# A change to a kernel

A Trainium2 kernel in raw Bass. Each change is traced through the code before it is run; then its result is given, and at the end why.

## The inputs

From the reference program:

~~~python
kernel_name = 'mk_adaln_ffn_d4_seqx_r4_18e123'
~~~

The reference program's inputs, by name, type and shape:

~~~text
x: float32 [8, 512, 256]
cond_1024: float32 [8, 256]
L0_cond_Wz: float32 [512, 256]
L0_cond_bz: float32 [256]
L0_cond_Wr: float32 [512, 256]
L0_cond_br: float32 [256]
L0_cond_Wh: float32 [512, 256]
L0_cond_bh: float32 [256]
L0_cond_Wp: float32 [256, 256]
L0_cond_bp: float32 [256]
L0_ffn_gate_w: float32 [256, 8]
L0_ffn_gate_b: float32 [8]
L0_ffn_w1: float32 [8, 256, 1024]
L0_ffn_b1: float32 [8, 1024]
L0_ffn_w2: float32 [8, 1024, 256]
L0_ffn_b2: float32 [8, 256]
L1_cond_router_W: float32 [512, 8]
L1_cond_router_bias: float32 [8]
L1_cond_w1: float32 [256, 512]
L1_cond_w3: float32 [256, 512]
L1_cond_w2: float32 [512, 256]
L1_cond_W1e: float32 [8, 256, 256]
L1_cond_W2e: float32 [8, 256, 256]
L1_ffn_w1: float32 [8, 256, 128]
L1_ffn_b1: float32 [8, 128]
L1_ffn_w2: float32 [8, 128, 256]
L1_ffn_b2: float32 [8, 256]
L1_ffn_centroids: float32 [8, 256]
L1_ffn_w_route: float32 [8, 256]
L2_cond_conv_b: float32 [256]
L2_cond_Wp: float32 [256, 128]
L2_cond_bp: float32 [128]
L2_cond_Ws: float32 [256, 64]
L2_cond_bs: float32 [64]
L2_cond_A_log: float32 [64]
L2_cond_dt_log: float32 [64]
L2_cond_Wo: float32 [64, 256]
L2_cond_bo: float32 [256]
L2_ffn_wf: float32 [256, 256]
L2_ffn_uf: float32 [256, 256]
L2_ffn_bf: float32 [256]
L2_ffn_wi: float32 [256, 256]
L2_ffn_ui: float32 [256, 256]
L2_ffn_bi: float32 [256]
L2_ffn_wc: float32 [256, 256]
L2_ffn_uc: float32 [256, 256]
L2_ffn_bc: float32 [256]
L2_ffn_wo: float32 [256, 256]
L2_ffn_uo: float32 [256, 256]
L2_ffn_bo: float32 [256]
L2_ffn_in_c: float32 [256]
L3_cond_weight: float32 [256, 256]
L3_ffn_w_router: float32 [256]
L3_ffn_W1: float32 [256, 1024]
L3_ffn_b1: float32 [1024]
L3_ffn_W2: float32 [1024, 256]
L3_ffn_b2: float32 [256]
~~~

## The kernel

This version passes the check below. Parts that the changes do not touch are left out, as marked.

~~~python
from contextlib import ExitStack
import numpy as np
import concourse.bass as bass
from concourse import mybir
F32 = mybir.dt.float32
F16 = mybir.dt.float16
U32 = mybir.dt.uint32
ALU = mybir.AluOpType
ACT = mybir.ActivationFunctionType
AX_X = mybir.AxisListType.X
P = 128
B, T, D = 8, 512, 256
KD = D // P
NTOK = B * T
STEPS = 16
TURNS = T // STEPS
CHUNK = 4
HSCALE = 256.0
WSCALE = 256.0
GSCALE = HSCALE * WSCALE
E = 8
RING = 4
TILE = 512
NTILE = NTOK // TILE
NSUB = TILE // P
# ... lines 26 to 29 left out
NBLK = NTOK // P
# ... lines 31 to 33 left out
NMAX = NTOK // ET
SIDE = (NET - NET // 2, NET // 2)
MW = 16
RW = MW + D
# ... lines 38 to 40 left out
GRING = 4
TOPK3 = T // 2
NS = 64
def build_program(nc, t, out):
    ctx = ExitStack()
    with ctx:
        def sb(name, shape, dt=F32):
            return ctx.enter_context(nc.sbuf_tensor(name, shape, dt))
        def sem(name):
            return ctx.enter_context(nc.semaphore(name))
        XT = sb("XT", [P, KD, NTOK])
        HT = sb("HT", [P, KD, NTOK])
        WA = sb("WA", [P, 8192])
        WB = sb("WB", [P, 11264])
        GB = sb("GB", [P, 8192])
        ident = sb("ident", [P, P])
        ones = sb("ones", [P, P])
        RL = 17
        row_ops = sb("row_ops", [RL, 4 * D])
# ... lines 60 to 66 stand in the diff
        part_row = sb("part_row", [2, 2])
        hid = sb("hid", [P, RING, TILE])
        hidf = hid[:].rearrange("p r c -> p (r c)")
# ... lines 70 to 75 left out
        XW = 2 * ES * RW
# ... lines 77 to 82 left out
        row_out0 = GB[:, 5120:5120 + GRING * 2 * RW].rearrange("p (n c d) -> p n c d", n=GRING, c=2)
        row_out1 = GB[:, 2816:2816 + 2 * NSUB * 2 * RW].rearrange("p (n s c d) -> p n s c d", n=2, s=NSUB, c=2)
        ZW = E * 2 * RW
        zeros = WA[:, 0:ZW]
# ... lines 87 to 89 left out
        bias_unit = WA[0:2, ZW + 3072:ZW + 3072 + STEPS * B // 2].bitcast(F16)
        strict = sb("strict", [P, P])
        gk = sb("gk", [P, 2, NBLK])
        slots = sb("slots", [P, 2, NBLK], U32)
# ... lines 94 to 187 left out
        beats = GB[:, 1536:2560].bitcast(F16).rearrange("p (s c) -> p s c", s=NSUB)
        ties = GB[:, 2560:2816].bitcast(F16).rearrange("p (s c) -> p s c", s=NSUB)
        first_row = GB[:, 2816:2820]
        rank = GB[:, 2820:2824]
        pick = GB[:, 2824:2828]
        xrow3 = WA[:, 0:1024].rearrange("p (n s d) -> p n s d", n=2, s=ES)
        hrow = WA[:, 5120:6144].rearrange("p (n d) -> p n d", n=GRING)
        b3_row = WA[:, 3648:3904]
        back = GB[:].rearrange("p (b d) -> p b d", d=D)
# ... lines 197 to 199 left out
        gdram = nc.dram_tensor("gates", [NTILE, E, TILE], F32, kind="Internal").ap()
        unscale = sb("unscale", [P, STEPS // 2, KD, B])
        hist = GB[:, 8192 - STEPS * 2 * KD * B:8192].rearrange("p (s j) -> p s j", s=STEPS)
        odd = lambda x: x.rearrange("p (j two) -> p j two", two=2)[:, :, 1]
        even = lambda x: x.rearrange("p (j two) -> p j two", two=2)[:, :, 0]
        entry = sb("entry", [P, KD * B])
# ... lines 206 to 212 left out
        keep = sb("keep", [P, KD * B])
        mix_times = sb("mix_times", [P, 2 * KD * B])
# ... lines 215 to 226 stand in the diff
        rh_part, rh_full = sem("rh_part"), sem("rh_full")
        h_part, h_full = sem("h_part"), sem("h_full")
        e_part, e_full = sem("e_part"), sem("e_full")
        keep_ready, mix_ready = sem("keep_ready"), sem("mix_ready")
        hist_copied = sem("hist_copied")
        vc, ac = sem("vector_link"), sem("scalar_link")
        prefer_ready = sem("prefer_ready")
# ... lines 234 to 243 left out
        moved = [sem(f"rows_moved{i}") for i in range(GRING)]
# ... lines 245 to 284 left out
        MOVED = 32 * NBLK // GRING
        SENT = NSUB * 2 * 16
        ROWS3 = 2 * NET
        BLK3 = 2 * NBLK
        TURNED3 = NBLK + 2 * NTILE
# ... lines 290 to 292 left out
        def cols(j, n=TILE):
            return bass.ds(j * TILE, n)
        def cols_of(b):
            return bass.ds(b * P, P)
        class Link:
            def __init__(self, eng, link_sem):
                self.eng, self.sem, self.n = eng, link_sem, 0
            def __call__(self, ins):
# ... lines 301 to 326 stand in the diff
                one = bass.ds(e, 1)
                sp.dma_start(w0_up[i], t["L0_ffn_w1"].rearrange("e (k p) f -> p e k f", p=P)[:, one]).then_inc(w0_loaded[i], 16)
# ... lines 329 to 345 left out
            for i, (name, n) in enumerate((("L2_cond_A_log", NS), ("L2_cond_dt_log", NS), ("L2_cond_bp", 2 * NS), ("L2_cond_bs", NS))):
                column(small_all[0:n, i:i + 1], col(name, 0, n)).then_inc(w2s_loaded, 16)
            for g, name in enumerate(("bf", "bi", "bc", "bo")):
# ... lines 349 to 352 left out
            sp.wait_ge(prefer_ready, 2 * E + 7)
            for dst, name in ((wsh1, "w1"), (wsh3, "w3"), (wsh2, "w2")):
                sp.dma_start(dst, t["L1_cond_" + name].rearrange("(k p) f -> p k f", p=P)).then_inc(w1_loaded, 16)
            for l in range(2):
                chunks = xg[l][0:E * CAP].rearrange("(e c p n) d -> c p e (n d)", e=E, p=P, n=2)
                for c in range(NMAX):
                    sp.dma_start(chunks[c], zeros.rearrange("p (e q) -> p e q", e=E)).then_inc(xg_zeroed[l], 16)
                sp.dma_start(xg[l][E * CAP:].rearrange("(p n) d -> p (n d)", p=P), zeros[:, 0:2 * RW]).then_inc(xg_zeroed[l], 16)
            for c in range(2):
                sp.dma_start(picked_out.rearrange("(c p n) d -> c p (n d)", c=2, p=P)[c], zeros[:, 0:NTOK // 2 * D // P]).then_inc(xg_zeroed[1], 16)
            def load_rows(l, i, n):
                at = sp.value_load(etab[0:1, 1, bass.ds(n, 1)], min_val=0, max_val=E * NMAX)
                sp.dma_start(xrow[:, i], xg[l].rearrange("(n s p) d -> p n s d", p=P, s=ES)[:, bass.ds(at, 1)]).then_inc(xrow_loaded[i], 16)
# ... lines 366 to 444 left out
            def store_batch(j):
                sp.wait_ge(out_rows, j + 1)
                for k in range(KD):
                    sp.dma_start(orows[:, j, k], HT[:, k, j * TILE:(j + 1) * TILE]).then_inc(stored, 16)
            for j in range(B):
                for q in range(GRING):
# ... lines 451 to 456 left out
            for j in range(B - 4, B):
                store_batch(j)
# ... lines 459 to 466 stand in the diff
            nc.gpsimd.iota(dest_row[:], [[P, NBLK], [NTOK, 2]], base=YFIRST, channel_multiplier=1,
                           allow_small_or_imprecise_dtypes=True).then_inc(const_ready, 1)
            nc.gpsimd.iota(dest_turn[:], [[STEPS, NBLK], [NTOK, 2]], base=YFIRST, channel_multiplier=0,
                           allow_small_or_imprecise_dtypes=True).then_inc(const_ready, 1)
            nc.gpsimd.iota(dest_first[:], [[-B, 1 + STEPS]], base=B, channel_multiplier=1,
                           allow_small_or_imprecise_dtypes=True).then_inc(const_ready, 1)
            nc.gpsimd.iota(pad_row[:], [[ET, NET], [P, ES]], base=0, channel_multiplier=1,
                           allow_small_or_imprecise_dtypes=True).then_inc(const_ready, 1)
            nc.gpsimd.iota(tile_no[:], [[1, NET]], base=0, channel_multiplier=0,
# ... lines 476 to 485 stand in the diff
                nc.gpsimd.memset(region[:, e:e + 1], float(e * CAP)).then_inc(prefer_ready, 1)
            nc.gpsimd.memset(unscale[:], 1.0 / HSCALE).then_inc(prefer_ready, 1)
# ... lines 488 to 503 stand in the diff
                pool.wait_ge(row_ready, b + 1)
                for c in range(2):
                    nc.gpsimd.indirect_dma_start(xg[0], bass.IndirectOffsetOnAxis(ap=slots[:, c, b:b + 1], axis=0),
                                                 row_out0[:, q, c], None).then_inc(moved[q], 16)
            def history(it, half):
                n = STEPS // 2
                made = hist[:, half * n:(half + 1) * n].rearrange("p s (k b two) -> p s k b two", k=KD, two=2)[:, :, :, :, 1]
                if it >= 2:
# ... lines 512 to 519 stand in the diff
                if it == GRING + 1:
                    pool.wait_ge(xg_zeroed[0], ZEROED[0])
                    for b in range(GRING - 1):
                        scatter_block(b)
                if it > GRING:
                    scatter_block(it - 2)
                for half in range(2):
                    history(it, half)
            for b in range(TURNS - 2, NBLK):
                scatter_block(b)
            def store_tile(l, n, x):
# ... lines 531 to 534 left out
                for s in range(ES):
                    nc.gpsimd.indirect_dma_start(yg, bass.IndirectOffsetOnAxis(ap=y_dest[:, x, s:s + 1], axis=0),
# ... lines 537 to 542 left out
            for j in range(NTILE):
                pool.wait_ge(slots_ready, NBLK + j + 1)
                for s in range(NSUB):
                    pool.wait_ge(row_ready, NBLK + j * NSUB + s + 1)
# ... lines 547 to 551 left out
            nc.gpsimd.memset(ssm_y1[NS:NS + 1], 1.0).then_inc(prefer_ready, 1)
            pool.sem_inc(o2_added, 4)
            with pool.Fori(0, NTILE // 2) as j2:
                for i in range(2):
                    for m in range(KD):
                        n = j2 * 4 + i * 2 + m
                        pool.wait_ge(o2_tanh, n + 1)
                        x_t = XT[:, m, cols(j2 * 2 + i)]
                        nc.gpsimd.tensor_tensor(x_t, x_t, y2[:, i, m], ALU.add).then_inc(o2_added, 1)
            pool.wait_ge(o2_added, 2 * B + 4)
            for b in range(NBLK):
                pool.wait_ge(ranked, b // NSUB + 1)
                pool.wait_ge(row_ready, BLK3 + b // 2 + 1)
                nc.gpsimd.indirect_dma_start(picked_rows, bass.IndirectOffsetOnAxis(ap=slots[:, 0, b:b + 1], axis=0),
                                             hrow[:, b % GRING], None).then_inc(moved[b % GRING], 16)
            picked = picked_out.rearrange("(b n s p) d -> p b n s d", b=B, s=ES, p=P)
            for j in range(B):
# ... lines 569 to 571 left out
                for b in range(j * NSUB, (j + 1) * NSUB):
                    nc.gpsimd.indirect_dma_start(back[:, b], None, picked_out,
                                                 bass.IndirectOffsetOnAxis(ap=slots[:, 0, b:b + 1], axis=0)
# ... lines 575 to 585 stand in the diff
                return x[:].rearrange("p (k b) -> p k b", k=KD)
            def both(x):
                return x.rearrange("p (a d) -> p a d", a=1).to_broadcast([P, 2, D])
            def block_rows(b, bank):
                q = b % GRING
                act.wait_ge(row_psum, b + 1)
                if b >= GRING:
                    act.wait_ge(moved[q], 32 * (b // GRING))
                nc.scalar.copy(row_out0[:, q, :, MW:], both(bank)).then_inc(row_ready, 1)
# ... lines 595 to 600 stand in the diff
                    act.wait_ge(r_psum, n)
                    nc.scalar.activation(flat(gate_r), gate_in(r_bank, s), ACT.Tanh, scale=0.5 / GSCALE).then_inc(r_ready, 1)
                    act.wait_ge(z_psum, n)
# ... lines 604 to 609 stand in the diff
                        block_gate(it - 1)
                    if (s + 1) % CHUNK == 0:
                        q = s // CHUNK
                        act.wait_ge(p_psum, it * (STEPS // CHUNK) + q + 1)
                        pin = p_bank[:, 0:KD * (STEPS // CHUNK) * B].rearrange("p (m c) -> p m c", m=KD)
                        nc.scalar.activation(flat(entry), pin[:, :, q * B:(q + 1) * B], ACT.Tanh, scale=1.0 / GSCALE).then_inc(p_ready, 1)
            for it in range(TURNS):
                gru_turn(it, *banks[it % 2 * 4:it % 2 * 4 + 4])
            block_rows(NBLK - 1, banks[1][:, 0:D])
            block_gate(NBLK - 1)
            link = Link(act, ac)
            def hidden(S, n, count, func, bias, done):
                act.wait_ge(S["up_psum"], count + 1)
                act.wait_ge(S["hid_used"], count + 1)
                nc.scalar.activation(hid[:, n], banks[n][:], func, bias=bias).then_inc(S[done], 1)
# ... lines 625 to 627 left out
            act.sem_inc(ffn[0]["hid_ready"], RING)
# ... lines 629 to 646 left out
            def rows_out(j, s):
                act.wait_ge(row_psum, NBLK + 2 * j + s // 2 + 1)
                if j >= 2:
                    act.wait_ge(sent[j % 2], j // 2 * SENT)
                nc.scalar.copy(row_out1[:, j % 2, s, :, MW:], both(banks[6][:, s % 2 * D:(s % 2 + 1) * D])).then_inc(row_ready, 1)
            def score_tanh(j):
                act.wait_ge(score_in, NBLK + j + 1)
# ... lines 654 to 671 left out
            def copy_up(i, expert):
                nc.scalar.copy(w1_up[i], w1e[:, expert]).then_inc(up_copied, 1)
            def copy_down(i, expert):
                nc.scalar.copy(w1_down[i], w2e[:, expert]).then_inc(down_copied, 1)
# ... lines 676 to 699 left out
            def square(j):
                act.wait_ge(x_added, NTILE + j + 1)
                if j:
                    act.wait_ge(logit_psum, NBLK + NTILE + j)
# ... lines 704 to 706 left out
            def logits_copy(j):
                act.wait_ge(logit_psum, NBLK + NTILE + j + 1)
                if j:
                    act.wait_ge(logit_turned, j)
                nc.scalar.copy(gate_logitT, banks[7][0:RL]).then_inc(logitT_ready, 1)
# ... lines 712 to 717 left out
            def gates_copy(j):
# ... lines 719 to 721 left out
                nc.scalar.copy(gT[:, j % 2], banks[6][0:NSUB * E, 0:P]).then_inc(gT_ready, 1)
# ... lines 723 to 752 left out
            nc.scalar.activation(small2[:, 5:7], small2[:, 5:7], ACT.Ln, bias=1.0).then_inc(softplus_log, 1)
            for g in range(4):
                act.wait_ge(wz_psum, g + 1)
                nc.scalar.copy(wz[:, g], banks[g][0:NS + 1, 0:D]).then_inc(wz_ready, 1)
            for h in range(2):
                for j in range(h * HB, (h + 1) * HB):
                    c = slice(j * TILE, (j + 1) * TILE)
                    bank = banks[j % 4 * 2]
                    act.wait_ge(p2_psum, j * 2 + 1)
                    nc.scalar.activation(ssm_b[:, c], bank[0:NS], ACT.Identity, bias=small_all[0:NS, 2:3]).then_inc(ssm_taken[0], 1)
                    nc.scalar.activation(ssm_c[:, c], bank[NS:2 * NS], ACT.Tanh, bias=small_all[NS:2 * NS, 2:3]).then_inc(ssm_taken[0], 1)
# ... lines 764 to 767 left out
                nc.scalar.activation(ssm[:, c], ssm[:, c], ACT.Ln, bias=1.0).then_inc(softplus_log, 1)
            act.wait_ge(cell_ready, 2)
            act.sem_inc(gate2_ready, 6)
# ... lines 771 to 778 left out
            for m in range(KD):
                act.wait_ge(cpart_psum, m + 1)
                nc.scalar.activation(cpart[:, m], banks[6 + m][:], ACT.Identity, bias=gb2[:, 3, m:m + 1]).then_inc(cpart_ready, 1)
# ... lines 782 to 789 left out
            act.sem_inc(c3_ready, 2)
            with act.Fori(0, B // 4) as j4:
                for j, m in ((j4 * 4 + x, m) for x in range(4) for m in range(KD)):
                    act.wait_ge(c3_psum, j * 2 + m + 1 + 4)
                    nc.scalar.activation(HT[:, m, cols(j)], banks[m][:], ACT.Identity, scale=d3[:, m, bass.ds(j, 1)]).then_inc(c3_ready, 1)
            def take_scores(j):
# ... lines 796 to 798 left out
                nc.scalar.copy(srow[:, j % 2], banks[6][:]).then_inc(s3_row, 1)
            take_scores(0)
            for j in range(B):
# ... lines 802 to 807 left out
                for h in range(2):
# ... lines 809 to 812 left out
                    nc.scalar.copy(hrow[:, 2 * h:2 * h + 2].rearrange("p n d -> p (n d)"), banks[h][:]).then_inc(row_ready, 1)
                for k in range(KD):
                    act.wait_ge(base_psum, 2 * j + k + 1)
                    nc.scalar.copy(HT[:, k, j * TILE:(j + 1) * TILE], banks[4 + k][:]).then_inc(base_ready, 1)
            S = ffn[3]
            act.sem_inc(S["hid_ready"], RING)
            with act.Fori(0, B // 4) as j4:
                for j, f in ((j4 * 4 + x, f) for x in range(4) for f in range(F3)):
                    act.wait_ge(S["up_psum"], j * F3 + f + 1)
                    act.wait_ge(S["hid_used"], j * F3 + f + 1)
                    nc.scalar.activation(hid0[:, f], banks[f % RING][:, 0:ET], ACT.Gelu_apprx_tanh, bias=b3_up[:, f:f + 1]
                                         ).then_inc(S["hid_ready"], 1)
# ... lines 825 to 852 stand in the diff
                nc.vector.tensor_scalar(entry_s[:], entry[:], HSCALE, None, ALU.mult).then_inc(e_full, 1)
                dve.wait_ge(e_full, n)
# ... lines 855 to 862 left out
            def route_block(b, logit_bank, rank_bank, total_bank):
                q = b % GRING
# ... lines 865 to 894 left out
                if b >= GRING:
                    dve.wait_ge(moved[q], 32 * (b // GRING))
# ... lines 897 to 908 left out
                for c, mask in enumerate((r_mask1, r_mask2)):
# ... lines 910 to 923 left out
            def route_turn(it):
                bank = banks[it % 2 * 4 + 3]
                return route_block(it - 1, bank[:, 64:64 + E], bank[:, 72:72 + E], bank[:, 80:80 + E])
            ROUTE_AT = {4: 3, 5: 3, 6: 3, 7: 3, 8: 1, 12: 1, 14: 3, 15: 3}
            NP = STEPS // CHUNK
# ... lines 929 to 935 stand in the diff
            link(V.tensor_scalar(dest_first[:, 0:1], dest_first[:, 0:1], float(-B), float(T), ALU.add, ALU.mult))
            link(V.scalar_tensor_tensor(dest_first[:, 0:1], dest_first[:, 1:2], 1.0 - B * T, dest_first[:, 0:1], ALU.mult, ALU.add))
# ... lines 938 to 940 left out
            for it in range(TURNS):
                if it:
                    routes.append(route_turn(it))
                for s in range(STEPS):
                    n = it * STEPS + s
# ... lines 946 to 954 left out
                    dve.wait_ge(keep_ready, n + 1)
                    nc.vector.tensor_tensor(odd(mix_plus[:]), keep[:], h, ALU.mult).then_inc(mix_ready, 1)
# ... lines 957 to 963 stand in the diff
                    nc.vector.tensor_tensor(h_low[:], odd(hist[:, s]), odd(h_high[:]), ALU.subtract).then_inc(h_part, 1)
                    if (s + 1) % CHUNK == 0:
# ... lines 966 to 969 left out
                    if it:
                        for _ in range(ROUTE_AT.get(s, 0)):
# ... lines 972 to 974 left out
            for _ in route_block(NBLK - 1, banks[0][:, 0:E], banks[2][:, 0:E], banks[3][:, 0:E]):
# ... lines 976 to 1004 left out
            dve.wait_ge(ranks_taken, NBLK)
# ... lines 1006 to 1026 left out
            dve.sem_inc(S["out_free"], 1)
# ... lines 1028 to 1053 left out
            def expert_tiles(l):
                take_rows(l, 0, 0)
                first = 4 if l == 0 else 0
# ... lines 1057 to 1079 left out
            dve.sem_inc(S["out_free"], 1)
            dve.sem_inc(S["hid_ready"], RING)
# ... lines 1082 to 1089 left out
            def shared_out(j):
# ... lines 1091 to 1095 left out
                dve.sem_inc(ffn[1]["out_done"], 1)
            wide = lambda x: x.to_broadcast([P, NSUB, E])
            def choose(j):
                dve.wait_ge(logit_psum, NBLK + j + 1)
# ... lines 1100 to 1102 left out
                dve.wait_ge(score_th, NBLK + j + 1)
# ... lines 1104 to 1107 left out
                dve.wait_ge(masks_ready, NBLK + j + 1)
# ... lines 1109 to 1126 left out
            def place(j):
                dve.wait_ge(prefix_psum, NBLK + j + 1)
                V.tensor_tensor(q_pos, banks[7][:, 64:64 + NSUB * E].rearrange("p (s e) -> p s e", e=E),
                                region[:].rearrange("p (a e) -> p a e", a=1).to_broadcast([P, NSUB, E]), ALU.add).then_inc(ranks_taken, 1)
                dve.wait_ge(ranks_taken, NBLK + j + 1)
# ... lines 1132 to 1143 left out
            for j in range(NTILE):
# ... lines 1145 to 1151 left out
                else:
                    dve.wait_ge(prefix_psum, NBLK + NTILE + 1)
# ... lines 1154 to 1175 left out
            def gates(j):
# ... lines 1177 to 1182 left out
            dve.sem_inc(S["out_free"], 1)
            dve.sem_inc(S["hid_ready"], RING)
# ... lines 1185 to 1209 left out
            def mixture_tile(j):
# ... lines 1211 to 1233 left out
                dve.sem_inc(S["out_done"], 1)
# ... lines 1235 to 1288 left out
            dve.sem_inc(o2_sum, 4)
# ... lines 1290 to 1306 left out
            with dve.Fori(0, B // 2) as j2:
                for i in range(2):
                    j = j2 * 2 + i
                    dve.wait_ge(c3_psum, j * 2 + 2)
                    for k in range(KD):
                        V.tensor_scalar(hid[:, 2 * i + k], XT[:, k, cols(j)], ys3[:, k, bass.ds(j, 1)], None, ALU.mult).then_inc(xs3_ready, 1)
            link(V.memset(first_row, -float(TILE)))
            def compare(j):
                row = srow[:, j % 2]
                dve.wait_ge(s3_row, j + 1)
                for s in range(NSUB):
                    V.tensor_tensor(smask[:, s], row[:, s * P:(s + 1) * P], ident[:], ALU.mult).then_inc(own, 1)
# ... lines 1319 to 1323 left out
                V.tensor_tensor(x_t, x_t, HT[:, :, j * TILE:(j + 1) * TILE], ALU.add).then_inc(xh_sum, 1)
# ... lines 1325 to 1347 left out
            dve.sem_inc(S["out_free"], 1)
            dve.wait_ge(xgT_psum, ROWS3 + 1)
            V.tensor_copy(flat(xgT[:, 0]), banks[6][:]).then_inc(xgT_ready, 1)
            def finish_batch(j):
                for q in range(NSUB):
                    dve.wait_ge(moved[q], MOVED3 + 16 * B + 16 * (j + 1))
                    at = HT[:, q // 2, j * TILE + q % 2 * D:j * TILE + (q % 2 + 1) * D]
                    b = j * NSUB + q
                    ins = V.scalar_tensor_tensor(at, back[:, b], gk[:, 0, b:b + 1], at, ALU.mult, ALU.add)
# ... lines 1357 to 1368 left out
                if j:
                    finish_batch(j - 1)
# ... lines 1371 to 1391 stand in the diff
            def projections(it, r_bank, z_bank, c_bank, p_bank):
                gate_banks = (r_bank, z_bank, c_bank, p_bank)
                def bias(g, m):
                    w = W if g < 3 else NP * B
                    nc.tensor.matmul(gate_banks[g][:, m * w:(m + 1) * w], gbias_part[:, g, m * P:(m + 1) * P], bias_unit[:, 0:w],
                                     start=m == 0, stop=False, skip_group_check=True)
                def inputs(g, m, k):
                    nc.tensor.matmul(gate_banks[g][:, m * W:(m + 1) * W], wx[:, g, k, m * P:(m + 1) * P],
                                     xview[:, k, bass.ds(it * STEPS, STEPS)], start=False, stop=False, skip_group_check=True)
                return bias, inputs
            def recur(bank, g, width, s, part, wait):
                for a in range(2):
                    if wait:
                        wait(a)
                    for m in range(KD):
                        for k in range(KD):
                            for w in range(2 - a):
                                last = nc.tensor.matmul(bank[:, m * width + s * B:m * width + (s + 1) * B],
                                                        wpart[:, g, w, k, m * P:(m + 1) * P],
                                                        part[a][:, k * B:(k + 1) * B],
                                                        start=False, stop=True, skip_group_check=True)
# ... lines 1413 to 1419 stand in the diff
                if k == KD - 1:
                    i.then_inc(logit_psum, 1)
            def block_turn(b, o, k, first):
                if k == 0 and not first:
                    pe.wait_ge(logits_taken, b + 1)
                i = nc.tensor.matmul(o[:, k * P:(k + 1) * P], hturn[:, b % 2, k], ident[:],
                                     start=first and k == 0, stop=k == KD - 1, is_transpose=True, skip_group_check=True)
                if k == KD - 1:
                    i.then_inc(row_psum, 1)
            def block_ranks(b, o, w, first):
                if w is strict:
                    pe.wait_ge(masks_ready, b + 1)
                    if not first:
                        pe.wait_ge(row_ready, b + 1)
# ... lines 1434 to 1442 stand in the diff
                        inputs(g, m, k)
                if it:
                    b = it - 1
                    if s in (2, 3):
                        block_logits(b, p_bank[:, 64:64 + E], s - 2, False)
                    if s in (6, 7):
                        block_turn(b, p_bank[:, 128:128 + D], s - 6, False)
                    if s == 12:
# ... lines 1451 to 1462 stand in the diff
                        wait = lambda a: pe.wait_ge(e_part, (it * NP + s // CHUNK) * 2 + a + 1)
                    else:
                        wait = lambda a: pe.wait_ge(h_part, (n - 1) * 2 + a + 1)
# ... lines 1466 to 1472 stand in the diff
                        if it and s == 11:
                            pe.wait_ge(row_ready, it)
                        recur(gates[3], 3, NP * B, s // CHUNK, h_parts,
# ... lines 1476 to 1487 stand in the diff
            pe.wait_ge(p_ready, TURNS * NP + 1)
            b = NBLK - 1
# ... lines 1490 to 1495 left out
            half_of = lambda m: slice(m * P, (m + 1) * P)
            pe.wait_ge(rw_loaded, 9 * 16)
            pe.wait_ge(cent_ready, 2)
            for k in range(KD):
                nc.tensor.transpose(banks[7][:, k * 2 * E:k * 2 * E + E], cent[:, half_of(k)], ident[0:E, 0:E])
                last = nc.tensor.transpose(banks[7][:, k * 2 * E + E:(k + 1) * 2 * E], route[:, half_of(k)], ident[0:E, 0:E])
# ... lines 1502 to 1508 left out
            pe.sem_inc(S["hid_used"], F0)
# ... lines 1510 to 1542 left out
            def turn_pair(l, j):
                pe.wait_ge(pair_summed, l * NTILE + j + 1)
                if l == 0 and j:
                    pe.wait_ge(row_ready, NBLK + j * NSUB)
                    pe.wait_ge(ranks_taken, NBLK + j)
# ... lines 1548 to 1554 left out
            def turn_rows(j, h):
                if h == 0:
                    pe.wait_ge(x_added, j + 1)
                else:
                    pe.wait_ge(row_ready, NBLK + j * NSUB + 2)
# ... lines 1560 to 1570 left out
            def ranks(j):
                pe.wait_ge(masks_ready, NBLK + j + 1)
# ... lines 1573 to 1579 left out
                nc.tensor.matmul(o, ones[:], q_total.rearrange("p (a e) -> p a e", a=1).to_broadcast([P, NSUB, E]),
                                 start=False, stop=True, skip_group_check=True).then_inc(prefix_psum, 1)
# ... lines 1582 to 1587 left out
            pe.sem_inc(S["hid_used"], RING)
# ... lines 1589 to 1668 left out
            def turn_gates(j):
                pe.wait_ge(gates_ready, j + 1)
                pe.wait_ge(x_added, NTILE + j + 1)
                nc.tensor.transpose(banks[6][0:NSUB * E, 0:P], g_w[:, j % 2].rearrange("p e s -> p (e s)"), ident[:]).then_inc(gT_psum, 1)
            S = ffn[2]
            pe.sem_inc(S["hid_used"], RING)
# ... lines 1675 to 1753 left out
            pe.wait_ge(prefer_ready, 2 * E + 8)
# ... lines 1755 to 1792 left out
            pe.sem_inc(c3_psum, 4)
# ... lines 1794 to 1817 left out
            for j in range(B):
                if j + 1 < B:
                    scores(j + 1)
                for h in range(2):
                    if j:
                        pe.wait_ge(row_ready, BLK3 + 2 * j + h - 1)
                    turn_batch(j, HT, h, banks[h]).then_inc(row_psum, 1)
                pe.wait_ge(xh_sum, j + 1)
                for h in range(2):
                    if j:
                        pe.wait_ge(base_ready, 2 * j + h - 1)
                    turn_batch(j, XT, h, banks[4 + h]).then_inc(base_psum, 1)
# ... lines 1830 to 1839 left out
            pe.sem_inc(S["hid_used"], F3)
# ... lines 1841 to 1882 left out
~~~

## The check

Each version is built for the chip and then run in the instruction-level simulator with its race detector on. The run must end, and the outputs must be finite and agree with the reference within bounds. A version can fail by a data race, a semaphore race, a deadlock, NaN or inf, wrong values, a read of memory that it has not written, or a refusal by the build. The simulator fills memory that was never written with NaN and refuses most reads of bytes that still belong to an earlier tile.

## Change 1, to the kernel above

~~~diff
--- before.py
+++ after.py
@@ -60,7 +60,7 @@
         condrow = row_ops[0:B, 0:D]
         condT = sb("condT", [P, KD, B])
         banks = [ctx.enter_context(nc.psum_tensor(f"bank{i}", [P, 512], F32)) for i in range(8)]
-        xstage = GB[:].rearrange("p (n s d) -> p n s d", n=B, s=NSUB)
+        xstage = HT[:].rearrange("p k c -> p (k c)").rearrange("p (n s d) -> p n s d", n=B, s=NSUB)
         wx = WB[:, 0:1536].rearrange("p (g k m) -> p g k m", g=3, k=KD)
         wraw = WB[:, 1536:3584].rearrange("p (g k m) -> p g k m", g=4, k=KD)
         wpart = WB[:, 4096:6144].bitcast(F16).rearrange("p (g n k m) -> p g n k m", g=4, n=2, k=KD)
@@ -215,12 +215,12 @@
         mix_plus = sb("mix_plus", [P, 2 * KD * B])
         const_ready = sem("const_ready")
         x_loaded = [sem(f"x_loaded{i}") for i in range(B // 2)]
-        xT_psum = [sem(f"xT_psum{k}") for k in range(KD)]
-        xT_copied = [sem(f"xT_copied{k}") for k in range(KD)]
+        xT_psum = sem("xT_psum")
+        xT_copied = sem("xT_copied")
         gru_w_loaded = sem("gru_w_loaded")
         gru_b_loaded = sem("gru_b_loaded")
         row_made = sem("row_made")
-        wsplit, wsplit_high = sem("wsplit"), sem("wsplit_high")
+        wsplit, wsplit_high, wx_scaled = sem("wsplit"), sem("wsplit_high"), sem("wx_scaled")
         condT_psum = sem("condT_psum")
         r_psum, z_psum, c_psum, p_psum = (sem(f"{n}_psum") for n in "rzcp")
         r_ready, z_ready, c_ready, p_ready = (sem(f"{n}_ready") for n in "rzcp")
@@ -301,26 +301,22 @@
                 ins.then_inc(self.sem, 1)
                 self.n += 1
                 self.eng.wait_ge(self.sem, self.n)
-        NSPLIT = 4 + 3 + 1
+        NSPLIT = 4 + 1
+        XFIRST = B // 2
+        XTURNS = NBLK - B - 1
         wscale = lambda g: WSCALE / (2 if g == 2 else 1)
         block = ctx.enter_context(nc.Block())
         @block.sync
         def _(sp):
             xrows = t["x"].rearrange("b (s p) d -> p b s d", p=P)
-            def load_x(j):
-                sp.dma_start(xstage[:, j], xrows[:, j]).then_inc(x_loaded[j // 2], 16)
+            def load_x(j, s):
+                sp.dma_start(xstage[:, j, s], xrows[:, j, s]).then_inc(x_loaded[j // 2], 16)
+            for j in range(B):
+                load_x(j, slice(0, 1))
             for g, n in enumerate(("br", "bz", "bh", "bp")):
                 sp.dma_start(gbias[:, g], t["L0_cond_" + n].rearrange("(a m) -> a m", a=1).partition_broadcast(2)).then_inc(gru_b_loaded, 16)
-            for j in range(B // 2):
-                load_x(j)
-            sp.dma_start(condrow, t["cond_1024"]).then_inc(gru_w_loaded, 16)
-            for g, n in enumerate(("Wr", "Wz", "Wh")):
-                w = t["L0_cond_" + n].rearrange("(k p) m -> p k m", p=P)
-                sp.dma_start(wx[:, g], w[:, 0:KD]).then_inc(gru_w_loaded, 16)
-                sp.dma_start(wraw[:, g], w[:, KD:]).then_inc(gru_w_loaded, 16)
-            sp.dma_start(wraw[:, 3], t["L0_cond_Wp"].rearrange("(k p) m -> p k m", p=P)).then_inc(gru_w_loaded, 16)
-            for j in range(B // 2, B):
-                load_x(j)
+            for j in range(B):
+                load_x(j, slice(1, NSUB))
             def column(dst, src):
                 return sp.dma_start(dst, src, allow_slow_non_contiguous=True)
             def load_expert(i, e):
@@ -459,8 +455,14 @@
             sp.wait_ge(stored, B * KD * 16)
         @block.gpsimd
         def _(pool):
+            nc.gpsimd.memset(ident[:], 0.0).then_inc(row_made, 1)
             nc.gpsimd.memset(part_row[:, 0:1], 0.0).then_inc(row_made, 1)
             nc.gpsimd.memset(part_row[:, 1:2], 1.0).then_inc(row_made, 1)
+            pool.wait_ge(row_made, 3)
+            nc.gpsimd.affine_select(out=ident[:], in_=ident[:], compare_op=ALU.not_equal, fill=1.0, base=0,
+                                    pattern=[[-1, P]], channel_multiplier=1).then_inc(row_made, 1)
+            nc.gpsimd.memset(part_row[0:1, 0:1], 1.0).then_inc(row_made, 1)
+            nc.gpsimd.memset(part_row[0:1, 1:2], 0.0).then_inc(row_made, 1)
             nc.gpsimd.memset(bias_unit, WSCALE).then_inc(const_ready, 1)
             nc.gpsimd.memset(mix_times[:], 0.0).then_inc(const_ready, 1)
             nc.gpsimd.memset(ones16[:], 1.0).then_inc(const_ready, 1)
@@ -476,10 +478,6 @@
                            allow_small_or_imprecise_dtypes=True).then_inc(const_ready, 1)
             nc.gpsimd.iota(tile_first[:], [[ET, NMAX]], base=0, channel_multiplier=0,
                            allow_small_or_imprecise_dtypes=True).then_inc(const_ready, 1)
-            pool.wait_ge(row_made, 2)
-            nc.gpsimd.memset(part_row[0:1, 0:1], 1.0).then_inc(row_made, 1)
-            nc.gpsimd.memset(part_row[0:1, 1:2], 0.0).then_inc(row_made, 1)
-            nc.gpsimd.memset(ident[:], 0.0).then_inc(row_made, 1)
             nc.gpsimd.memset(ones[:], 1.0).then_inc(const_ready, 1)
             for e in range(E):
                 nc.gpsimd.memset(prefer[:, e:e + 1], float(E - e)).then_inc(prefer_ready, 1)
@@ -488,16 +486,11 @@
             nc.gpsimd.memset(rw[:, 2], 0.0).then_inc(prefer_ready, 1)
             nc.gpsimd.memset(rsq[:], 0.0).then_inc(prefer_ready, 1)
             nc.gpsimd.memset(strict[:], 1.0).then_inc(prefer_ready, 1)
-            nc.gpsimd.memset(zeros, 0.0).then_inc(prefer_ready, 1)
-            pool.wait_ge(prefer_ready, 2 * E + 5)
+            pool.wait_ge(prefer_ready, 2 * E + 4)
             nc.gpsimd.affine_select(out=strict[:], in_=strict[:], compare_op=ALU.is_gt, fill=0.0, base=0,
                                     pattern=[[1, P]], channel_multiplier=-1).then_inc(prefer_ready, 1)
             nc.gpsimd.memset(rsq[:, :, RL - 1:RL], 1.0).then_inc(prefer_ready, 1)
-            pool.wait_ge(row_made, 5)
-            nc.gpsimd.affine_select(out=ident[:], in_=ident[:], compare_op=ALU.not_equal, fill=1.0, base=0,
-                                    pattern=[[-1, P]], channel_multiplier=1).then_inc(const_ready, 1)
-            pool.sem_inc(hist_copied, 2)
-            hview = HT[:].rearrange("p k (b t) -> p t k b", b=B)
+            nc.gpsimd.memset(zeros, 0.0).then_inc(prefer_ready, 1)
             def scatter_block(b):
                 q = b % GRING
                 pool.wait_ge(slots_ready, b + 1)
@@ -512,8 +505,6 @@
                     pool.wait_ge(row_psum, it - 1)
                 pool.wait_ge(h_full, it * STEPS + (half + 1) * n)
                 nc.gpsimd.tensor_tensor(hturn[:, it % 2].rearrange("p k (s b) -> p s k b", b=B)[:, half * n:(half + 1) * n], made, unscale[:],
-                                        ALU.mult).then_inc(hist_copied, 1)
-                nc.gpsimd.tensor_tensor(hview[:, it * STEPS + half * n:it * STEPS + (half + 1) * n], made, unscale[:],
                                         ALU.mult).then_inc(hist_copied, 1)
             pool.sem_inc(hist_copied, 2)
             for it in range(TURNS):
@@ -575,11 +566,17 @@
                                                  ).then_inc(moved[b % GRING], 16)
         @block.scalar
         def _(act):
+            for g, n in enumerate(("Wr", "Wz", "Wh")):
+                w = t["L0_cond_" + n].rearrange("(k p) m -> p k m", p=P)
+                nc.scalar.dma_start(wx[:, g], w[:, 0:KD]).then_inc(gru_w_loaded, 16)
+                nc.scalar.dma_start(wraw[:, g], w[:, KD:]).then_inc(gru_w_loaded, 16)
+            nc.scalar.dma_start(wraw[:, 3], t["L0_cond_Wp"].rearrange("(k p) m -> p k m", p=P)).then_inc(gru_w_loaded, 16)
+            nc.scalar.dma_start(condrow, t["cond_1024"]).then_inc(gru_w_loaded, 16)
             act.wait_ge(gru_w_loaded, 8 * 16)
+            for g in range(3):
+                nc.scalar.mul(wx[:, g], wx[:, g], GSCALE).then_inc(wx_scaled, 1)
             for g in range(4):
                 nc.scalar.mul(wpart[:, g, 0], wraw[:, g], wscale(g)).then_inc(wsplit_high, 1)
-            for g in range(3):
-                nc.scalar.mul(wx[:, g], wx[:, g], GSCALE).then_inc(wsplit, 1)
             def gate_in(b, s):
                 return b[:, 0:2 * STEPS * B].rearrange("p (m c) -> p m c", m=KD)[:, :, s * B:(s + 1) * B]
             def flat(x):
@@ -595,6 +592,10 @@
             def block_gate(b):
                 act.wait_ge(score_in, b + 1)
                 nc.scalar.activation(r_t, r_d, ACT.Tanh, scale=0.5).then_inc(score_th, 1)
+            xblocks = XT[:].rearrange("p k (b s c) -> p k b s c", b=B, s=NSUB)
+            def copy_x(q, turned):
+                act.wait_ge(xT_psum, XFIRST + q - B + 1)
+                nc.scalar.copy(xblocks[:, :, q % B, q // B], turned.rearrange("p (k c) -> p k c", k=KD)).then_inc(xT_copied, 1)
             def gru_turn(it, r_bank, z_bank, c_bank, p_bank):
                 for s in range(STEPS):
                     n = it * STEPS + s + 1
@@ -604,6 +605,10 @@
                     nc.scalar.activation(flat(gate_z), gate_in(z_bank, s), ACT.Tanh, scale=0.5 / GSCALE).then_inc(z_ready, 1)
                     act.wait_ge(c_psum, n)
                     nc.scalar.activation(even(mix_plus[:]).rearrange("p (k b) -> p k b", k=KD), gate_in(c_bank, s), ACT.Tanh, scale=1.0 / GSCALE).then_inc(c_ready, 1)
+                    if it == 0 and s == 6:
+                        copy_x(B, banks[7][:, 0:2 * P])
+                    if it < XTURNS and s == 14:
+                        copy_x(it + B + 1, banks[4 - it % 2 * 4][:, 256:256 + 2 * P])
                     if it and s == 8:
                         block_rows(it - 1, p_bank[:, 128:128 + D])
                     if it and s == 11:
@@ -825,28 +830,27 @@
         @block.vector
         def _(dve):
             link = Link(dve, vc)
-            for k in range(KD):
-                dve.sem_inc(xT_copied[k], 1)
             dve.wait_ge(gru_b_loaded, 4 * 16)
-            dve.wait_ge(row_made, 4)
+            dve.wait_ge(row_made, 6)
             link(nc.vector.tensor_scalar(gbias, gbias, HSCALE, None, ALU.mult))
             link(nc.vector.tensor_copy(gbias_hi, gbias))
             link(nc.vector.tensor_tensor(gbias_rest, gbias, gbias_hi, ALU.subtract))
             link(nc.vector.tensor_scalar(gbias_rest, gbias_rest, part_row[:, 1:2], None, ALU.mult))
             nc.vector.scalar_tensor_tensor(gbias_part, gbias_hi, part_row[:, 0:1], gbias_rest, ALU.mult, ALU.add
                                            ).then_inc(wsplit, 1)
-            with dve.Fori(0, B) as j:
-                for k in range(KD):
-                    dve.wait_ge(xT_psum[k], j + 1)
-                    nc.vector.tensor_copy(XT[:, k, bass.ds(j * T, T)], banks[4 + k][:]).then_inc(xT_copied[k], 1)
+            xblocks = XT[:].rearrange("p k (b s c) -> p k b s c", b=B, s=NSUB)
+            for q in range(XFIRST):
+                dve.wait_ge(xT_psum, q + 1)
+                nc.vector.tensor_copy(xblocks[:, :, 2 * q:2 * q + 2, 0], banks[4 + q][:].rearrange("p (k b c) -> p k b c", k=KD, b=2)
+                                      ).then_inc(xT_copied, 1)
             dve.wait_ge(gru_w_loaded, 8 * 16)
             for g in range(4):
                 dve.wait_ge(wsplit_high, g + 1)
                 nc.vector.scalar_tensor_tensor(wpart[:, g, 1], wraw[:, g], wscale(g), wpart[:, g, 0], ALU.mult, ALU.subtract
                                                ).then_inc(wsplit, 1)
             dve.wait_ge(condT_psum, 1)
-            nc.vector.tensor_copy(condT[:].rearrange("p k b -> p (k b)"), banks[6][:, 0:KD * B])
-            nc.vector.tensor_copy(entry[:], banks[6][:, 0:KD * B]).then_inc(p_ready, 1)
+            nc.vector.tensor_copy(condT[:].rearrange("p k b -> p (k b)"), banks[3][:, 0:KD * B])
+            nc.vector.tensor_copy(entry[:], banks[3][:, 0:KD * B]).then_inc(p_ready, 1)
             def split_entry(n):
                 dve.wait_ge(p_ready, n)
                 nc.vector.tensor_scalar(odd(h_high[:]), entry[:], HSCALE, None, ALU.mult).then_inc(e_part, 1)
@@ -929,7 +933,7 @@
             split_entry(1)
             dve.wait_ge(rw_loaded, 9 * 16)
             dve.wait_ge(prefer_ready, 2 * E + 7)
-            dve.wait_ge(const_ready, 11)
+            dve.wait_ge(const_ready, 10)
             link(V.tensor_copy(r_base[:], region[:]))
             link(V.tensor_scalar(dest_first[:, 2:], dest_first[:, 2:], 0.0, None, ALU.is_ge))
             link(V.tensor_reduce(dest_first[:, 1:2], dest_first[:, 2:], AX_X, ALU.add))
@@ -957,7 +961,7 @@
                     dve.wait_ge(c_ready, n + 1)
                     dve.wait_ge(mix_ready, n + 1)
                     if s % (STEPS // 2) == 0:
-                        dve.wait_ge(hist_copied, (it * 2 + 1 + s // (STEPS // 2)) * 2)
+                        dve.wait_ge(hist_copied, it * 2 + 1 + s // (STEPS // 2))
                     nc.vector.tensor_tensor_scan(h_high[:], mix_times[:], mix_plus[:], 0.0, ALU.mult, ALU.add).then_inc(h_part, 1)
                     nc.vector.tensor_tensor_scan(hist[:, s], mix_times[:], mix_plus[:], 0.0, ALU.mult, ALU.add).then_inc(h_full, 1)
                     dve.wait_ge(h_full, n + 1)
@@ -1371,21 +1375,20 @@
             finish_batch(B - 1)
         @block.tensor
         def _(pe):
-            pe.wait_ge(const_ready, 11)
-            for j in range(B):
-                pe.wait_ge(x_loaded[j // 2], 2 * 16)
+            pe.wait_ge(row_made, 4)
+            for q in range(XFIRST):
+                pe.wait_ge(x_loaded[q], 2 * 16)
                 for k in range(KD):
-                    pe.wait_ge(xT_copied[k], j + 1)
-                    for s in range(NSUB):
-                        last = nc.tensor.transpose(banks[4 + k][:, s * P:(s + 1) * P], xstage[:, j, s, k * P:(k + 1) * P], ident[:])
-                    last.then_inc(xT_psum[k], 1)
+                    for b in range(2):
+                        at = (k * 2 + b) * P
+                        last = nc.tensor.transpose(banks[4 + q][:, at:at + P], xstage[:, 2 * q + b, 0, k * P:(k + 1) * P], ident[:])
+                last.then_inc(xT_psum, 1)
             pe.wait_ge(gru_w_loaded, 8 * 16)
             for k in range(KD):
-                last = nc.tensor.transpose(banks[6][:, k * B:(k + 1) * B], condrow[:, k * P:(k + 1) * P], ident[0:B, 0:B])
+                last = nc.tensor.transpose(banks[3][:, k * B:(k + 1) * B], condrow[:, k * P:(k + 1) * P], ident[0:B, 0:B])
             last.then_inc(condT_psum, 1)
-            for k in range(KD):
-                pe.wait_ge(xT_copied[k], B + 1)
-            pe.wait_ge(wsplit, NSPLIT)
+            pe.wait_ge(const_ready, 10)
+            pe.wait_ge(xT_copied, XFIRST)
             xview = XT[:].rearrange("p k (b t) -> p k t b", b=B)
             NP = STEPS // CHUNK
             W = STEPS * B
@@ -1413,7 +1416,7 @@
                 return last
             def block_logits(b, o, k, first):
                 if k == 0:
-                    pe.wait_ge(hist_copied, 4 * b + 8)
+                    pe.wait_ge(hist_copied, 2 * b + 4)
                     pe.wait_ge(rw_loaded, 9 * 16)
                 i = nc.tensor.matmul(o, hturn[:, b % 2, k], rw[:, 0, k, 0:E],
                                      start=first and k == 0, stop=k == KD - 1, skip_group_check=True)
@@ -1434,9 +1437,17 @@
                 i = nc.tensor.matmul(o, w[:], r_w, start=first, stop=True, skip_group_check=True)
                 if w is ones:
                     i.then_inc(prefix_psum, 1)
-            def beside_step(it, s, bias, inputs, p_bank):
+            def turn_x(q, k, bank, o, first):
+                pe.wait_ge(x_loaded[q % B // 2], 4 * 16)
+                i = nc.tensor.matmul(bank[:, o + k * P:o + (k + 1) * P], xstage[:, q % B, q // B, k * P:(k + 1) * P], ident[:],
+                                     start=first, stop=True, is_transpose=True, skip_group_check=True)
+                if k == KD - 1:
+                    i.then_inc(xT_psum, 1)
+            def beside_step(it, s, bias, inputs, p_bank, x_bank):
+                if it == 0 and s == STEPS - 1:
+                    pe.wait_ge(xT_copied, XFIRST + 1)
                 if it + 1 < TURNS:
-                    for g, m in {0: ((0, 0), (0, 1)), 2: ((1, 0),), 3: ((1, 1),), 6: ((2, 0),), 7: ((2, 1),), 12: ((3, 0),), 13: ((3, 1),)}.get(s, ()):
+                    for g, m in {0: ((0, 0), (0, 1)), 2: ((1, 0),), 3: ((1, 1),), 6: ((2, 0),), 7: ((2, 1),), 15: ((3, 0), (3, 1))}.get(s, ()):
                         bias(g, m)
                     for g, m, k in {1: ((0, 0, 0),), 4: ((0, 1, 0),), 5: ((0, 1, 1),), 8: ((1, 0, 1),), 9: ((1, 1, 0),), 10: ((1, 1, 1),),
                                     11: ((2, 0, 0),), 14: ((2, 1, 0),)}.get(s, ()):
@@ -1451,12 +1462,18 @@
                         block_ranks(b, p_bank[:, 72:72 + E], strict, False)
                     if s == 13:
                         block_ranks(b, p_bank[:, 80:80 + E], ones, False)
+                if it < XTURNS and s in (12, 13):
+                    turn_x(it + B + 1, s - 12, x_bank, 256, False)
+                if it == 0 and s in (4, 5):
+                    turn_x(B, s - 4, banks[7], 0, s == 4)
             def beside_chunk(it, s, inputs):
                 if it + 1 < TURNS:
                     inputs(*{3: (0, 0, 1), 7: (1, 0, 0), 11: (2, 0, 1), 15: (2, 1, 1)}[s])
             def gru_turn(it, gates, next_gates):
                 bias, inputs = projections((it + 1) & (TURNS - 1), *next_gates)
                 h_parts, rh_parts = (odd(h_high[:]), h_low[:]), (rhpart[:, 0], rhpart[:, 1])
+                if it:
+                    pe.wait_ge(xT_copied, XFIRST + 1 + min(it, XTURNS))
                 for s in range(STEPS):
                     n = it * STEPS + s
                     if s % CHUNK == 0:
@@ -1466,7 +1483,7 @@
                     recur(gates[0], 0, W, s, h_parts, wait).then_inc(r_psum, 1)
                     recur(gates[1], 1, W, s, h_parts, None).then_inc(z_psum, 1)
                     recur(gates[2], 2, W, s, rh_parts, lambda a: pe.wait_ge(rh_part, n * 2 + a + 1)).then_inc(c_psum, 1)
-                    beside_step(it, s, bias, inputs, gates[3])
+                    beside_step(it, s, bias, inputs, gates[3], next_gates[0])
                     if (s + 1) % CHUNK == 0:
                         if it and s == STEPS - 1:
                             pe.wait_ge(ranks_taken, it)
@@ -1476,12 +1493,16 @@
                               lambda a: pe.wait_ge(h_part, n * 2 + a + 1)).then_inc(p_psum, 1)
                         beside_chunk(it, s, inputs)
             bias, inputs = projections(0, *banks[0:4])
+            pe.wait_ge(wsplit, 1)
             for g in range(4):
+                if g < 3:
+                    pe.wait_ge(wx_scaled, g + 1)
                 for m in range(KD):
                     bias(g, m)
                     if g < 3:
                         for k in range(KD):
                             inputs(g, m, k)
+            pe.wait_ge(wsplit, NSPLIT)
             for it in range(TURNS):
                 a = it % 2 * 4
                 gru_turn(it, banks[a:a + 4], banks[4 - a:8 - a])
~~~

### Trace

1. The diff in order.
- `xstage` moves from GB to HT: 8·4·256 = 8192 floats, and KD·NTOK = 8192.
- `xT_psum` and `xT_copied` become single semaphores; `wx_scaled` is new.
- NSPLIT is 5, XFIRST is 4, XTURNS is 32−8−1 = 23.
- SP loads x as s=0 for all batches, then s=1..3, all on `x_loaded[j//2]`. The weights move to the scalar queue.
- Pool builds `ident` first, on `row_made`. `zeros` moves after `strict`, and the HT history copy goes.
- Scalar scales wx before wpart and gains `copy_x`.
- Vector copies four banks of x, and reads condT from `banks[3]`.
- `const_ready` waits drop to 10. `hist_copied` waits halve.
- PE transposes only s=0 up front, puts condT in `banks[3]`, adds `turn_x`, moves bias g=3 to s=15, and moves the wsplit wait to after the first projections.

2. HT capacity. The view fits exactly. The removed `hview` write was the only printed early writer of HT. Whether an omitted line of layer 0 reads HT as hidden state, or aliases it early, is not visible, so no finding rests there. The GB history starts at 8192−512 = 7680 and no longer overlaps `xstage`.

3. Pool counts.
- `row_made`: ident, part, part give 3. The wait on 3 precedes affine_select (4), then two row memsets (6). PE waits 4 and Vector waits 6. Pool keeps a strict FIFO per core, and the select stands before the two memsets, so 4 stands for the select.
- `prefer_ready`: 2E for prefer and region, then unscale, rw, rsq and strict give 2E+4, which the new wait asks. The select, rsq row and zeros give 2E+7, the value SP and Vector wait for.
- `const_ready` lost the ident select, 11 to 10.

4. `hist_copied`. The surviving `sem_inc` gives 2 and each half adds 1. Vector at it=5, s=0 waits 11. Turn 4's first half brings 2+8+1 = 11. At s=8 it waits 12, turn 4's second half. PE waits 2b+4 for block b, and after turn b the count is 2+2(b+1). At b=0 this is 4 on both sides. The counts agree.

5. `x_loaded[q]` receives four DMAs: two with s=0, two with s=1..3. PE first waits `2 * 16`. Can later DMAs supply part of 32? SP issues all of them with no wait between. The Trainium skill's DMA page says completion is not FIFO per issuing engine and that DMAs in flight sharing one semaphore can satisfy a partial wait early. So fast SDMA engines could supply increments from the s=1..3 loads while a slow engine still owes s=0. This is a possible fault, depending on schedule and on how the checker treats one queue. It stays open as a secondary candidate. The later wait of 4·16 is the total and is sound.

6. First x transposes. Bank 4+q holds (k, b, c) at (k·2+b)·128. Vector reads it as k, b, c into batches 2q, 2q+1 and subblock 0, so the layouts match. PE waits `xT_copied` 4 before the projections, so banks 4..7 are free before turn 0.

7. Late x blocks. Turn 0 carries q=8 at s=4,5 and q=9 at s=12,13; turn `it` carries q=it+9.
- Scalar waits 4+q−8+1. For q=8 that is 5, for q=9 it is 6, and PE's increments are numbered the same.
- Inputs for turn 8 are issued in turn 7, after `xT_copied` reaches 4+1+7 = 12, that is four early copies plus q=8..15.
- Turn 15 waits 20, covering q to 23. Turn 23 waits 28, covering q to 31. Turn 31 waits 28 and no more is produced.
Each subblock arrives before its first reader.

8. PSUM for `turn_x`. `next_gates[0]` uses columns 0..255 for gates, and x goes to 256..511. The bias at s=0 starts the bank and clears its bits, so start=False at s=12 and 13 overwrites. Next-bank g=0 inputs finish by s=5. Scalar reads at s=14 while PE writes next banks 2 and 3, and the next turn's recurrence on that bank waits for the copy. For q=8 `banks[7]` is started at s=4, and its bias at s=15 follows `pe.wait_ge(xT_copied, XFIRST + 1)`. Both are ordered. The copies put fp32 PSUM data into SBUF on ScalarE, which is legal.

9. Weights. Scalar waits 8·16 for 3+3+1+1 DMAs, the full total. `wx_scaled` g+1 guards inputs g, and wsplit 1 comes from gbias_part, the first such increment. wpart is first used in recur, after wsplit 5. These hold.

10. `banks[3]`. PE writes condT to columns 0..15 and raises `condT_psum`. Vector reads it with `nc.vector.tensor_copy(condT[:]..., banks[3][:, 0:KD * B])` and again for `entry`, raising `p_ready`. Then PE, for g=3, m=0, runs `bias(3, 0)`, a start=True matmul onto `gate_banks[3]` = `banks[3]`, columns 0..31. Does anything hold that matmul until Vector has read? PE's waits in between are `const_ready` 10 (Pool), `xT_copied` 4, `wsplit` 1 and `wx_scaled` 1, 2, 3. The Vector increments among them, xT copies and gbias_part, precede the condT copies in Vector's program. None of these is `p_ready`.

11. Would `wsplit` NSPLIT cover it? It stands after the projection loop, and its fifth increment precedes the condT copies too. The first PE wait that depends on them is `e_part`, inside turn 0, after the bias writes. The timing also leans the wrong way: Scalar raises `wx_scaled` 3 and only then begins four wpart muls, and Vector waits `wsplit_high` 4 before it reaches condT. PE meanwhile has just the g=2 bias and inputs before g=3. The old code used `banks[6]`, whose next PE write came at s=2 of turn 0, behind `e_part`; the new bank removes that protection.

12. Effect. The PSUM page of the Trainium skill says a TensorE write and a VectorE access on one bank and quadrant need a semaphore between them. Here the pair is unordered on the same bytes. If the bias lands first, condT and the initial state hold bias products, finite but wrong. No deadlock follows, since `p_ready` still arrives.

13. Weighing. The unordered write and read of `banks[3]` is present on every schedule and a race detector should meet it, ahead of the wrong values it causes. The partial `x_loaded` wait is earlier in the program but only possible, so a semaphore race ranks second. The forecast is a data race between the g=3 bias matmul and Vector's condT and entry copies.

Verdict before the run: it fails with a data race (chance of passing: 5 in 100).

### Result

The version failed with a semaphore race.

~~~text
SemaphoreRace: SP (I-64) increments semaphore 101:x_loaded0 from 32 to 48 and is not ordered after PE (I-20837)'s wait for it >= 32, which can be met by SP (I-52) (incremented it to 16), SP (I-53) (incremented it to 32) and also by SP (I-53) (incremented it to 32) and this update: on hardware the wait may pass after either.
~~~

## Trying a fix

Step 5 found it: SP I-64 takes `x_loaded0` from 32 to 48, unordered with PE I-20837's wait for 32, which I-52 and I-53 should meet. The late loads need a semaphore of their own, waited for in full. Step 10's unguarded `banks[3]` gets a `p_ready` wait.

~~~diff
--- before.py
+++ after.py
@@ -216,4 +216,5 @@
         const_ready = sem("const_ready")
         x_loaded = [sem(f"x_loaded{i}") for i in range(B // 2)]
+        x_rest = sem("x_rest")
         xT_psum = sem("xT_psum")
         xT_copied = sem("xT_copied")
@@ -310,12 +311,12 @@
         def _(sp):
             xrows = t["x"].rearrange("b (s p) d -> p b s d", p=P)
-            def load_x(j, s):
-                sp.dma_start(xstage[:, j, s], xrows[:, j, s]).then_inc(x_loaded[j // 2], 16)
+            def load_x(j, s, done):
+                sp.dma_start(xstage[:, j, s], xrows[:, j, s]).then_inc(done, 16)
             for j in range(B):
-                load_x(j, slice(0, 1))
+                load_x(j, slice(0, 1), x_loaded[j // 2])
             for g, n in enumerate(("br", "bz", "bh", "bp")):
                 sp.dma_start(gbias[:, g], t["L0_cond_" + n].rearrange("(a m) -> a m", a=1).partition_broadcast(2)).then_inc(gru_b_loaded, 16)
             for j in range(B):
-                load_x(j, slice(1, NSUB))
+                load_x(j, slice(1, NSUB), x_rest)
             def column(dst, src):
                 return sp.dma_start(dst, src, allow_slow_non_contiguous=True)
@@ -1439,5 +1440,5 @@
                     i.then_inc(prefix_psum, 1)
             def turn_x(q, k, bank, o, first):
-                pe.wait_ge(x_loaded[q % B // 2], 4 * 16)
+                pe.wait_ge(x_rest, B * 16)
                 i = nc.tensor.matmul(bank[:, o + k * P:o + (k + 1) * P], xstage[:, q % B, q // B, k * P:(k + 1) * P], ident[:],
                                      start=first, stop=True, is_transpose=True, skip_group_check=True)
@@ -1498,4 +1499,6 @@
                 if g < 3:
                     pe.wait_ge(wx_scaled, g + 1)
+                else:
+                    pe.wait_ge(p_ready, 1)
                 for m in range(KD):
                     bias(g, m)
~~~

Each `x_loaded` now totals 32, and `x_rest` totals 8·16 = 128, so both waits ask for everything. One semaphore is added, as many as the original kernel used in the printed parts. The `p_ready` wait closes the `banks[3]` overwrite and cannot deadlock: Vector's condT copies need only `condT_psum`, the loads and Scalar's muls, all available before it. The remaining risk is a fault in left-out readers of HT, whose early history copy the change removed. Chance of passing: 82 in 100.

The patched version read memory that it had not written, or went out of bounds.

~~~text
RuntimeError: Attempt to read data for sbuf tensor GB (id: 10) accessed memory that's partially uninitialized
~~~

### A second try, on top of the first

The first race is gone; a fault that it hid now shows. The message names a read of GB, `partially uninitialized`, but no instruction. The old `xstage` covered all 8192 columns of GB, so every later GB read found written bytes. `xstage = HT[:]` removed that, and first writes are now needed. The likely reader is `scatter_block`: it sends whole rows `row_out0[:, q, c]` of RW = 272 columns, while `block_rows` writes only `MW:`, 256 of them. The 16-column header is written in left-out lines, likely in part. `row_out1[..., MW:]` in `rows_out` has the same shape. A repair must give GB defined bytes before any use. A linked Vector memset of GB does this for both row buffers, ahead of every `xT_copied`, `wsplit` and `p_ready` increment.

~~~diff
--- before.py
+++ after.py
@@ -832,4 +832,5 @@
         def _(dve):
             link = Link(dve, vc)
+            link(nc.vector.memset(GB[:], 0.0))
             dve.wait_ge(gru_b_loaded, 4 * 16)
             dve.wait_ge(row_made, 6)
~~~

All of GB is written before Vector's first x copy, and PE's projections wait for `xT_copied` 4, so later PE, Scalar and Pool uses of GB follow the memset. The old `xstage` DMAs filled all of GB, so no early buffer should live there. A left-out load into GB that waits only for `condT_psum` could race with it. Another hidden fault, such as a reader of the old HT history, remains possible. Chance of passing: 77 in 100.

The patched version passed the check.

The run confirms the three edits together, not one by one; the patched version was not run on a chip. It cures the reported race by full totals and gives GB defined bytes. It also adds order: Vector clears all of GB first, `turn_x` waits for every late load, and PE's g=3 bias waits for Vector's wpart splits. The first try's list of what the condT copies need was short: they also stand behind Vector's waits for `gru_b_loaded`, `row_made` and `xT_psum`. None of these needs the g=3 bias, so the `p_ready` wait still cannot deadlock. That GB's unwritten bytes were row headers was inferred from left-out lines. A repair needs defined bytes only before the read, not before any use of GB. The printed code does not show that any output depends on these bytes: in the kernel before the change the x loads had filled them, and it passed. For this second fault the memset may therefore do no more than satisfy the check.

## Why change 1 failed

The rule is in the Trainium skill's DMA page: a DMA's 16 increments come from engines that finish independently, so a later DMA in flight can fill an earlier one's count. Before the change only two DMAs fed each `x_loaded` semaphore, so 32 was the whole total. A chip would be at risk too: the page reports stale partitions on trn2 from this pattern, and PE could transpose rows of x not yet landed.

The second fault has another rule: when a buffer moves, the bytes it wrote go with it. The x loads had filled GB before any other use, and later readers could rely on written bytes there without a write of their own. The check refuses such a read. The message names only GB, so which columns were read is not shown; whole-row sends of `row_out0` are the likely case.

The trace in hindsight. Step 5 found the exact fault, then left it open as "possible" and dependent on "how the checker treats one queue". Step 13 ranked it behind `banks[3]`. The DMA page gives no completion order between DMAs of one issuing engine, and a wait for 32 of 64 with all four DMAs unordered is a race on every schedule. It also stands at PE's first x transposes, before any write to `banks[3]`.

The `banks[3]` finding of steps 10 and 11 holds by the printed waits, but no run tested it alone; the patched version guards it with `pe.wait_ge(p_ready, 1)`. Step 11 misdates the next PE write to the old bank: `banks[6]` is g=2 of the next gates, so s=6 of turn 0, not s=2, still behind `e_part`.

Step 2 asked who else uses HT and noted that the GB history no longer overlaps `xstage`, but not which GB bytes only the x loads used to fill. The run of the first try showed that to be a further fault.

To carry over. When a change adds DMAs to a semaphore that already has a wait, recount the total: a wait below that total is a semaphore race if some increment that it does not count is ordered neither after the wait nor after the increments that it counts. Issue in order from one queue gives neither order. When it moves a buffer, also ask which later reads relied on the bytes that the buffer used to write.
